# A change to a kernel

A Trainium2 kernel in raw Bass. Each change is traced through the code before it is run; then its result is given, and at the end why.

## The inputs

From the reference program:

~~~python
kernel_name = 'mk_decoder_preln_d1_seqx_r4_0e5453'
~~~

The reference program's inputs, by name, type and shape:

~~~text
x: float32 [8, 512, 256]
ctx_1024: float32 [8, 512, 256]
L0_attn_W_A: float32 [16, 256]
L0_attn_W_V: float32 [256, 256]
L0_attn_W_O: float32 [256, 256]
L0_attn_b_O: float32 [256]
L0_xattn_WK: float32 [256, 256]
L0_xattn_WV: float32 [256, 256]
L0_xattn_WQ: float32 [256, 256]
L0_ffn_router_w: float32 [256, 16]
L0_ffn_wg_r: float32 [16, 256, 64]
L0_ffn_wu_r: float32 [16, 256, 64]
L0_ffn_wd_r: float32 [16, 64, 256]
L0_ffn_wg_s: float32 [2, 256, 128]
L0_ffn_wu_s: float32 [2, 256, 128]
L0_ffn_wd_s: float32 [2, 128, 256]
~~~

## The kernel

This version passes the check below. Parts that the changes do not touch are left out, as marked.

~~~python
from contextlib import ExitStack
import concourse.bass as bass
from concourse import mybir
P = 128
ALU = mybir.AluOpType
ACT = mybir.ActivationFunctionType
AX = mybir.AxisListType
F32 = mybir.dt.float32
F16 = mybir.dt.float16
BF16 = mybir.dt.bfloat16
U32 = mybir.dt.uint32
I32 = mybir.dt.int32
B, S, E = 8, 512, 256
H, D = 16, 16
NE, MR = 16, 64
C = S // P
K2 = E // P
NSH = 2
PAIRS = NE * MR // P
MID = NSH + PAIRS
# ... lines 21 to 45 left out
CONTEXT_IN = {2: 6, 3: 7}
LATE_AFTER = {5: (2,), 6: (3,), 7: (4, 5), 8: (6, 7), 9: (8, 9)}
UNITS = 4
class Signal:
    def __init__(self, sem, per_round, before=0):
        self.sem, self.per_round, self.before = sem, per_round, before
    def at(self, n, count):
        return n * self.per_round + (count + self.before)
class Banks:
# ... lines 55 to 59 left out
        self.ready, self.taken = Signal(ready, n, n), Signal(taken, n, n)
    def bank(self, use):
        return self.banks[self.order.index(use) % 2]
    def is_ready(self, it, use):
        return self.ready.at(it, self.order.index(use) + 1)
    def was_ready(self, it, use):
        return self.ready.at(it, self.order.index(use) + 1 - len(self.order))
    def is_taken(self, it, use):
        return self.taken.at(it, self.order.index(use) + 1)
    def is_free(self, it, use):
        return self.taken.at(it, self.order.index(use) - 1)
    def reach(self, eng, signal, it, use=None):
        key = (id(eng), signal is self.ready)
        at = self.reached.get(key, 0)
        to = len(self.order) if use is None else self.order.index(use)
        if to > at:
            eng.wait_ge(signal.sem, signal.at(it, at))
            eng.sem_inc(signal.sem, to - at)
# ... lines 78 to 83 left out
    def begin(self, eng, signal, use):
        eng.sem_inc(signal.sem, self.order.index(use))
# ... lines 86 to 90 left out
def decoder_layer(nc, x, xr, ctxT, wa, wv, wo, bo, wq, wk, wvx, rw, gu_s, wd_s, gu_r, wd_r, out):
    with ExitStack() as ctx:
# ... lines 93 to 98 left out
        def sig(name, per_batch, before=0):
            return Signal(sem(name), per_batch, before)
# ... lines 101 to 107 left out
        w_r = sb("w_r", [P, 2, K2, NE], F16)
# ... lines 109 to 135 left out
        cT = sb("cT", [P, 2, K2, S], F16)
# ... lines 137 to 142 left out
        h2 = sb("h2", [P, C, E])
# ... lines 144 to 151 left out
        h3 = sb("h3", [P, C, E])
        x_out = sb("x_out", [P, C, E])
        h3T = sb("h3T", [P, 2, K2, S], F16)
# ... lines 155 to 203 left out
        staged, at = {}, 0
# ... lines 205 to 226 left out
        turned = Banks(TURNED, [bank(f"turned{k}") for k in range(2)], sem("turned_ready"), sem("turned_taken"))
        score = Banks(SCORE, [bank(f"score{k}") for k in range(2)], sem("score_ready"), sem("score_taken"))
        rows = Banks(ROWS, [bank(f"rows{k}") for k in range(2)], sem("rows_ready"), sem("rows_taken"))
# ... lines 230 to 244 left out
        held = {eng.engine: sem(f"held_{n}") for n, eng in (("dve", nc.vector), ("pool", nc.gpsimd), ("sp", nc.sync))}
        x_loaded = sig("x_loaded", 16)
        xb_loaded = sig("xb_loaded", 16)
        c_loaded = [sem(f"c_loaded{n}") for n in range(B)]
        ctx_stored = [sem(f"ctx_stored{n}") for n in range(B)]
# ... lines 250 to 258 left out
        h_ready = [sig(f"h_ready{n}", 1 if n == 1 else 2, 1) for n in range(3)]
# ... lines 260 to 268 left out
        ctx_ready = sig("ctx_ready", UNITS)
        ctx_hi = sig("ctx_hi", UNITS)
        ctx_taken = sig("ctx_taken", UNITS)
        h1T_hi = sig("h1T_hi", 2)
        h1p_hi = sig("h1p_hi", 1)
        h1p_split = sig("h1p_split", 1)
# ... lines 275 to 280 stand in the diff
        z_summed = sig("z_summed", 1)
        z_hi = sig("z_hi", 1)
        z_split = sig("z_split", 1)
# ... lines 284 to 306 left out
        tanh_done = sig("tanh_done", MID)
        opened = sig("opened", PAIRS - 1)
        gated_done = sig("gated_done", MID)
        mid_hi = sig("mid_hi", MID)
        mid_split = sig("mid_split", MID, MID)
        y_ready = sig("y_ready", 2)
        y_taken = sig("y_taken", 2, 4)
        def hold(eng, signal, value):
            eng.wait_ge(signal.sem, value)
            eng.sem_inc(held[eng.engine], 1)
        def one_group(b):
            return isinstance(b, int) and b < 2
        def mix_sum(q):
            return h2[:].rearrange("p c e -> p (c e)").rearrange("p (g c e) -> p g c e", g=K2, c=C)[
                :, q // 2, :, P // 2 * (q % 2):P // 2 * (q % 2) + P // 2]
        def mix_sums(g):
            return h2[:].rearrange("p c e -> p (c e)").rearrange("p (g n) -> p g n", g=K2)[:, g]
# ... lines 324 to 329 left out
        def parts(t, *index):
            return [t[(slice(None), a, *index)] for a in range(2)]
        def iterations(eng, iteration, finish, start=1):
            if start <= 0:
                iteration(0, True, False, False, True)
            if start <= 1:
# ... lines 336 to 342 stand in the diff
            finish(B + 1, B - 1)
        def gate_slot(j, late):
            if late and j >= NSH:
                return toep_flat[:, 0:PAIRS * 2 * S].bitcast(F32)[:, (j - NSH) * S:(j - NSH + 1) * S]
            return gated[:, j % SLOTS]
        def mid_slot(j, half, late):
            if late and j >= NSH:
# ... lines 350 to 355 stand in the diff
            return (pairs[n][1][:, half, 2 * (u - K2):2 * (u - K2) + 2].rearrange("p c e -> p (c e)"), X_VX / X_W)
        block = ctx.enter_context(nc.Block())
        @block.sync
        def _(sp):
            def load_x(b, turned_in=None):
                if turned_in is not None:
                    sp.wait_ge(turned.ready.sem, turned.is_ready(turned_in, "h1.1"))
                elif not isinstance(b, int) or b > 0:
# ... lines 364 to 368 left out
                some = slice(2, C) if first else slice(0, C)
                sp.dma_start(x_in[:, some], rows_of[:, some]).then_inc(x_loaded.sem, 16)
            def load_residual(b):
                if not isinstance(b, int) or b > 0:
                    sp.wait_ge(rows.taken.sem, rows.is_taken(b, "o2"))
                sp.dma_start(x_bo[:], x[b].rearrange("(c p) e -> p c e", p=P)).then_inc(xb_loaded.sem, 16)
            def move_mix(b):
                for g in range(K2):
                    hold(sp, mix_split[g], mix_split[g].at(b - 1, 1))
                    sp.dma_start(mixT_by_k[:, g].rearrange("p a (c s) -> p (a c) s", s=P),
                                 mix[:, g].rearrange("p a c e -> p (a c e)"), transpose=True).then_inc(mixT_moved[g].sem, 16)
            def move_h1(b):
                sp.wait_ge(rows.ready.sem, rows.is_ready(b - 1, "v2"))
# ... lines 382 to 387 stand in the diff
                sp.dma_start(cT_ins[n], ctxT[n].rearrange("(k p) s -> p k s", p=P)).then_inc(c_loaded[n], 16)
            def store_context(n):
                sp.wait_ge(ctx_taken.sem, ctx_taken.at(n, UNITS))
# ... lines 391 to 393 left out
            def fetch_context(it, b):
                if isinstance(b, int):
                    sp.wait_ge(ctx_stored[b], 32)
                sp.wait_ge(turned.ready.sem, turned.is_ready(it, "p3"))
                sp.dma_start(qT[:].rearrange("p a k s -> p (a k s)"), q_dram[b]).then_inc(ctx_loaded.sem, 16)
                sp.dma_start(vx[:].rearrange("p a c e -> p (a c e)"), v_dram[b]).then_inc(ctx_loaded.sem, 16)
            def spread_comb(it, b):
                sp.wait_ge(turned.taken.sem, turned.is_taken(it, "combT"))
# ... lines 402 to 436 left out
            def iteration(it, f, m, d, n, c=None):
# ... lines 438 to 456 left out
                if f:
# ... lines 458 to 462 left out
                    for g in range(1 if m else 2):
                        heads = slice(0, H) if m else slice(H // 2 * g, H // 2 * g + H // 2)
# ... lines 465 to 483 left out
                    store_context(5)
                if c is not None:
# ... lines 486 to 495 stand in the diff
            iteration(0, True, False, False, True)
            iteration(1, True, True, False, True)
            sp.wait_ge(w_lo, len(pieces) - LATE_PIECES)
            iterations(sp, iteration, finish, 2)
            sp.wait_ge(y_stored.sem, y_stored.at(B, 16))
        @block.gpsimd
        def _(pool):
# ... lines 503 to 516 left out
            pool.sem_inc(mid_split.sem, MID)
            def reciprocal_deviation(b, n, half=0):
                some = slice(2 * half, 2 * half + 2) if n == 2 else slice(0, C)
                hold(pool, aggr_done[n], aggr_done[n].at(b, half + 1))
                pool.tensor_scalar(var_eps[n][:, some], mean_var[n][:, some, 1], EPS, X_H ** -2, ALU.add,
                                   ALU.mult).then_inc(eps_added[n].sem, 1)
                pool.wait_ge(eps_added[n].sem, eps_added[n].at(b, half + 1))
                pool.tensor_tensor(rstd[n][:, some], var_eps[n][:, some], minus_half[:, some],
                                   ALU.pow).then_inc(rstd_done[n].sem, 1)
            def part_mix(b, g):
                pool.wait_ge(mix_hi.sem, mix_hi.at(b - 1, g + 1))
                hi, lo = (mix[:, g, a].rearrange("p c e -> p (c e)") for a in range(2))
                pool.tensor_tensor(lo, mix_sums(g), hi, ALU.subtract).then_inc(mix_split[g].sem, 1)
# ... lines 530 to 534 left out
                pool.tensor_tensor(shift[:, 2:C], minus_mean[:, 2:C], rstd[1][:, 2:C], ALU.mult).then_inc(shift_made.sem, 1)
            def make_shift_x(b):
                pool.tensor_scalar(minus_mean_x[:], mean_var[0][:, :, 0], -1.0, None, ALU.mult).then_inc(mean_x_turned.sem, 1)
# ... lines 538 to 543 stand in the diff
                                   ALU.subtract).then_inc(mid_split.sem, 1)
            def finish(it, b):
                for j in range(MID):
# ... lines 547 to 553 left out
            def part_context_columns(n):
                for k in range(K2):
                    pool.wait_ge(c_hi.sem, c_hi.at(n, k + 1))
                    pool.tensor_tensor(cTs[n % 2][:, 1, k], cT_ins[n][:, k], cTs[n % 2][:, 0, k],
                                       ALU.subtract).then_inc(c_split.sem, 1)
            def iteration(it, f, m, d, n, c=None):
# ... lines 560 to 571 left out
                    part_context_columns(2)
                    part_context_columns(3)
                if m:
# ... lines 575 to 580 stand in the diff
                        part_context_columns(1)
                    if first and j in (0, 2):
                        part_context_columns(4 + j // 2)
# ... lines 584 to 591 left out
            for half in range(2):
                some = slice(2 * half, 2 * half + 2)
                aggr, eps, rstd_sem = half_x[2:] if not half else (aggr_done[0].sem, eps_added[0].sem, rstd_done[0].sem)
                pool.wait_ge(aggr, 1)
                pool.sem_inc(held[pool.engine], 1)
                pool.tensor_scalar(var_eps[0][:, some], mean_var[0][:, some, 1], EPS, X_H ** -2, ALU.add,
                                   ALU.mult).then_inc(eps, 1)
                pool.wait_ge(eps, 1)
                pool.tensor_tensor(rstd[0][:, some], var_eps[0][:, some], minus_half[:, some],
# ... lines 601 to 603 left out
        def _(act):
            act.sem_inc(y_stored.sem, 16)
            def part_weights(some):
                for i in some:
# ... lines 608 to 610 left out
                    act.activation(dst[:, 0, k, at], staged[name][:, k, at], ACT.Copy, scale=X_W).then_inc(w_hi, 1)
            def part_product():
                for k in range(K2):
                    act.wait_ge(qk_product, k + 1)
                    act.activation(w_qk[:, 0, k], wide[:, k, 0:E], ACT.Copy,
                                   scale=X_QK / (X_W * X_W * 16)).then_inc(qk_hi, 1)
            def part_turned(it, b, dst, hi, use):
                for k in range(K2):
                    act.wait_ge(turned.ready.sem, turned.is_ready(it, f"{use}.{k}"))
                    act.activation(dst[:, 0, k], turned.bank(f"{use}.{k}")[:], ACT.Copy).then_inc(hi.sem, 1)
            def part_h1(b):
                act.wait_ge(h_ready[0].sem, h_ready[0].at(b, 2))
                if not isinstance(b, int) or b > 3:
                    act.wait_ge(h1T_moved.sem, h1T_moved.at(b - 4, 16))
                act.activation(h1p[:, 0].rearrange("p k c e -> p c k e"), x_in[:].rearrange("p c (k e) -> p c k e", k=K2),
                               ACT.Copy).then_inc(h1p_hi.sem, 1)
            def normalise_x(b):
                act.wait_ge(shift_x_made.sem, shift_x_made.at(b, 1))
                for c in range(C):
                    last = act.activation(x_in[:, c], x_in[:, c], ACT.Identity, bias=shift_x[:, c:c + 1],
# ... lines 631 to 636 stand in the diff
                for c in (2, 3):
                    last = act.activation(h2[:, c], x_res[:, c], ACT.Identity, bias=shift[:, c:c + 1],
                                          scale=rstd[1][:, c:c + 1])
                last.then_inc(h2_normed.sem, 1)
            def take_first_mix(g):
                act.wait_ge(mix_ready.sem, mix_ready.at(0, g + 1))
                act.activation(h2[:, :, P * g:P * g + P], wide[:, g].rearrange("p (c e) -> p c e", c=C), ACT.Copy,
                               scale=X_MIX / (X_Z * X_V)).then_inc(mix_taken, 1)
# ... lines 645 to 650 stand in the diff
                    act.wait_ge(turned.ready.sem, turned.is_ready(it, f"mix.{q // 2}"))
                act.activation(mix_sum(q), quarter_part(q, 1), ACT.Copy,
                               scale=X_MIX / (X_Z * X_V)).then_inc(mix_rest.sem, 1)
            def take_mix(it, b, g):
                act.wait_ge(turned.taken.sem, turned.is_taken(it, f"mix.{g}"))
                act.wait_ge(mix_summed.sem, mix_summed.at(b - 1, g + 1))
                act.activation(mix[:, g, 0].rearrange("p c e -> p (c e)"), mix_sums(g), ACT.Copy).then_inc(mix_hi.sem, 1)
            def part_values(it, b, c):
                act.wait_ge(rows.ready.sem, rows.is_ready(it, f"v{c}"))
                act.activation(val[:, 0, c:c + 2].rearrange("p c e -> p (c e)"), rows.bank(f"v{c}")[:], ACT.Copy,
                               scale=X_V / (X_H * X_W)).then_inc(val_hi.sem, 1)
            def part_context_columns(n):
                act.wait_ge(c_loaded[n], 16)
                if n >= 2:
                    act.wait_ge(ctx_ready.sem, ctx_ready.at(n - 2, UNITS))
                for k in range(K2):
                    act.activation(cTs[n % 2][:, 0, k], cT_ins[n][:, k], ACT.Copy).then_inc(c_hi.sem, 1)
            def part_context(n, units):
                if n in SAME_PAIR and 0 in units:
                    act.wait_ge(ctx_stored[SAME_PAIR[n]], 32)
                for u in units:
                    act.wait_ge(ctx_ready.sem, ctx_ready.at(n, u + 1))
                    dst, scale = context_unit(n, u, 0)
                    act.activation(dst, wide[:, u % 2], ACT.Copy, scale=scale).then_inc(ctx_hi.sem, 1)
# ... lines 675 to 679 left out
            def part_prob(it, b, c):
                act.wait_ge(turned.ready.sem, turned.is_ready(it, f"pt{c}"))
# ... lines 682 to 684 left out
            def tanh(it, b, j, late=False):
                if not late or j < NSH:
                    act.wait_ge(mid_split.sem, mid_split.at(b, j + 1 - SLOTS))
                act.wait_ge(score.ready.sem, score.is_ready(it, f"g{j}"))
                act.activation(gate_slot(j, late), score.bank(f"g{j}")[:], ACT.Tanh,
                               scale=0.5 / (X_H * X_W)).then_inc(tanh_done.sem, 1)
            def part_mid(b, j, late=False):
                act.wait_ge(gated_done.sem, gated_done.at(b, j + 1))
                act.activation(mid_slot(j, 0, late), gate_slot(j, late), ACT.Copy).then_inc(mid_hi.sem, 1)
# ... lines 694 to 710 left out
            def part_z(b):
                if not isinstance(b, int) or b > 0:
                    act.wait_ge(z_stored.sem, z_stored.at(b, 0))
                act.wait_ge(score.taken.sem, score.is_taken(b, "z"))
                act.activation(z_parts[:, 0], z_exp[:], ACT.Copy, scale=z_rsum[:]).then_inc(z_hi.sem, 1)
            def keep_x(b):
                act.wait_ge(h_ready[2].sem, h_ready[2].at(b, 2))
                act.wait_ge(y_stored.sem, y_stored.at(b, 0))
                act.activation(x_out[:], x_res[:], ACT.Copy).then_inc(x_kept.sem, 1)
            def move_z(b):
                act.wait_ge(score.ready.sem, score.is_ready(b, "z"))
                act.wait_ge(z_split.sem, z_split.at(b - 1, 1))
                act.activation(z_exp[:], score.bank("z")[Z_SECOND:Z_SECOND + H, :], ACT.Copy).then_inc(z_moved.sem, 1)
# ... lines 724 to 728 left out
            def iteration(it, f, m, d, n, c=None):
# ... lines 730 to 776 left out
                for j in range(AHEAD):
                    if c is not None and j == 1:
                        part_context(c, range(UNITS))
# ... lines 780 to 794 left out
                if m:
                    part_turned(it, it - 1, h2T, h2T_hi, "h2")
                if first:
                    part_context(3, (1,))
                if m:
# ... lines 800 to 809 stand in the diff
                        act.wait_ge(ctx_stored[1], 32)
                    if m and j < C + AHEAD:
                        part_prob(it, it - 1, j - AHEAD)
# ... lines 813 to 820 left out
                        part_context_columns(4)
                    if first and j in CONTEXT_AT:
                        k, units = CONTEXT_AT[j]
# ... lines 824 to 833 stand in the diff
                    part_mid(it - 2, MID - 1)
                if n and d:
                    move_z(it + 1)
                    z_powers(it + 1)
                elif n:
                    part_turned(it, it + 1, h1T, h1T_hi, "h1")
            part_weights(range(2))
            part_turned(-1, 0, h1T, h1T_hi, "h1")
# ... lines 842 to 850 left out
        def _(dve):
# ... lines 852 to 854 left out
            for n in range(3):
                dve.sem_inc(h_ready[n].sem, 1)
            dve.sem_inc(y_taken.sem, 4)
            def part_weights(some):
                for i in some:
# ... lines 860 to 862 left out
                    dve.scalar_tensor_tensor(dst[:, 1, k, at], staged[name][:, k, at], X_W, dst[:, 0, k, at],
                                             ALU.mult, ALU.subtract).then_inc(w_lo, 1)
            def part_product():
                for k in range(K2):
                    dve.wait_ge(qk_hi, k + 1)
                    dve.scalar_tensor_tensor(w_qk[:, 1, k], wide[:, k, 0:E], X_QK / (X_W * X_W * 16), w_qk[:, 0, k],
                                             ALU.mult, ALU.subtract).then_inc(qk_lo, 1)
# ... lines 870 to 873 left out
            def aggregate(b, n, last, half=0):
                last.then_inc(stats_done[n].sem, 1)
                hold(dve, stats_done[n], stats_done[n].at(b, half + 1))
                for c in range(2 * half, 2 * half + 2) if n == 2 else range(C):
# ... lines 878 to 884 stand in the diff
                    last = dve.tensor_scalar(dst[:, c], src[:, c], mean_var[n][:, c, 0:1], rstd[n][:, c:c + 1],
                                             ALU.subtract, ALU.mult)
                    if c % 2:
                        last.then_inc(h_ready[n].sem, 1)
            def part_turned(it, b, dst, hi, use):
                for k in range(K2):
                    turned.take(dve, it, f"{use}.{k}")
                    dve.wait_ge(hi.sem, hi.at(b, k + 1))
                    dve.tensor_tensor(dst[:, 1, k], turned.bank(f"{use}.{k}")[:], dst[:, 0, k],
                                      ALU.subtract).then_inc(turned.taken.sem, 1)
            def part_h1(b):
                dve.wait_ge(h1p_hi.sem, h1p_hi.at(b - 3, 1))
                hi, lo = (h1p[:, a].rearrange("p k c e -> p c k e") for a in range(2))
                dve.tensor_tensor(lo, x_in[:].rearrange("p c (k e) -> p c k e", k=K2), hi,
                                  ALU.subtract).then_inc(h1p_split.sem, 1)
# ... lines 900 to 905 left out
            def part_mix(b, g):
                dve.wait_ge(mix_hi.sem, mix_hi.at(b - 1, g + 1))
                hi, lo = (mix[:, g, a].rearrange("p c e -> p (c e)") for a in range(2))
                dve.tensor_tensor(lo, mix_sums(g), hi, ALU.subtract).then_inc(mix_split[g].sem, 1)
            def z_max(b):
                score.take(dve, b, "z")
                if one_group(b):
                    dve.wait_ge(score.ready.sem, score.is_ready(b, "z"))
# ... lines 914 to 925 left out
            def part_values(it, b, c):
                rows.take(dve, it, f"v{c}")
                dve.wait_ge(val_hi.sem, val_hi.at(b, c // 2 + 1))
                dve.scalar_tensor_tensor(val[:, 1, c:c + 2].rearrange("p c e -> p (c e)"), rows.bank(f"v{c}")[:],
                                         X_V / (X_H * X_W), val[:, 0, c:c + 2].rearrange("p c e -> p (c e)"),
                                         ALU.mult, ALU.subtract).then_inc(rows.taken.sem, 1)
            def part_context(n, units):
                for u in units:
# ... lines 934 to 936 left out
                    dve.scalar_tensor_tensor(lo, wide[:, u % 2], scale, hi, ALU.mult,
                                             ALU.subtract).then_inc(ctx_taken.sem, 1)
            def score_max(it, b, c):
                score.take(dve, it, f"s{c}")
                dve.wait_ge(score.ready.sem, score.is_ready(it, f"s{c}"))
# ... lines 942 to 952 left out
            def part_prob(it, b, c):
# ... lines 954 to 956 left out
                dve.scalar_tensor_tensor(probT[:, 1, c % 2, 0:n], turned.bank(f"pt{c}")[:, 0:n], X_P,
                                         probT[:, 0, c % 2, 0:n], ALU.mult, ALU.subtract).then_inc(turned.taken.sem, 1)
            def attended(it, c):
                turned.take(dve, it, f"p{c}")
                dve.wait_ge(score.taken.sem, score.is_taken(it, f"s{c}"))
                dve.wait_ge(turned.ready.sem, turned.is_ready(it, f"p{c}"))
                dve.scalar_tensor_tensor(x_res[:, c], turned.bank(f"p{c}")[:, 0:E], s_rsum[:, c:c + 1], x_res[:, c],
                                         ALU.mult, ALU.add).then_inc(turned.taken.sem, 1)
            def open_gate(it, b, j, late=False):
# ... lines 966 to 971 left out
                dve.wait_ge(score.taken.sem, score.is_taken(it, f"g{j}"))
# ... lines 973 to 976 left out
            def pass_gate(it, b, j, late=False):
# ... lines 978 to 980 left out
                dve.wait_ge(rows.ready.sem, rows.is_ready(it, f"u{j}"))
# ... lines 982 to 988 left out
                dve.wait_ge(rows.taken.sem, rows.is_taken(it, f"u{j}"))
                dve.sem_inc(gated_done.sem, 1)
            def weigh_gate(it, b, j, late=False):
                loaded = comb_loaded[2 * (j - NSH) // PAIRS]
                dve.wait_ge(loaded.sem, loaded.at(b, 32))
                dve.wait_ge(rows.taken.sem, rows.is_taken(it, f"u{j}"))
# ... lines 995 to 1022 left out
            def route_top(it, b):
                rows.take(dve, it, "logit")
                dve.wait_ge(rows.ready.sem, rows.is_ready(it, "logit"))
# ... lines 1026 to 1031 left out
            def route_rest(b):
# ... lines 1033 to 1036 left out
                dve.tensor_tensor(e2_in[:], top[:, :, 1], top[:, :, 0], ALU.subtract).then_inc(shifted.sem, 1)
                dve.tensor_tensor(l_shift[:], logit[:], top[:, :, 0:1].to_broadcast([P, C, NE]),
                                  ALU.subtract).then_inc(shifted.sem, 1)
# ... lines 1040 to 1046 left out
            def part_z(b):
                dve.wait_ge(z_hi.sem, z_hi.at(b, 1))
                dve.scalar_tensor_tensor(z_parts[:, 1], z_exp[:], z_rsum[:], z_parts[:, 0], ALU.mult,
                                         ALU.subtract).then_inc(z_split.sem, 1)
# ... lines 1051 to 1074 left out
            def take_comb(it):
                turned.take(dve, it, "combT")
                dve.wait_ge(turned.ready.sem, turned.is_ready(it, "combT"))
# ... lines 1078 to 1084 left out
            def iteration(it, f, m, d, n, c=None):
# ... lines 1086 to 1137 left out
                if m:
                    dve.wait_ge(x_biased.sem, x_biased.at(it - 1, 1))
                    dve.wait_ge(x_kept.sem, x_kept.at(it - 2, 1))
                    for k in range(0, C, 2):
                        rows.take(dve, it, f"o{k}")
                        dve.wait_ge(rows.ready.sem, rows.is_ready(it, f"o{k}"))
# ... lines 1144 to 1179 left out
                for j in range(AHEAD, MID):
# ... lines 1181 to 1185 left out
                    if m and at == C:
# ... lines 1187 to 1191 left out
                        normalise(it - 1, it, 2, x_res, h3)
# ... lines 1193 to 1198 left out
                    if m:
                        if 0 <= at - 1 < C - 1:
                            attended(it, at - 1)
                        if 0 <= at - 2 < C - 2:
                            hold(dve, turned.taken, turned.is_taken(it, f"p{at - 2}"))
# ... lines 1204 to 1218 left out
                if not d:
                    for banks in (score, rows):
# ... lines 1221 to 1228 stand in the diff
                    score.reach(dve, score.taken, it)
                    z_max(it + 1)
                elif n:
                    part_turned(it, it + 1, h1T, h1T_hi, "h1")
# ... lines 1233 to 1236 left out
                if d and not (isinstance(it, int) and it == B):
                    add_y(it - 2)
            for half in range(2):
                loaded, stats_sem, aggr = half_x[0:3] if not half else (x_loaded.sem, stats_done[0].sem, aggr_done[0].sem)
                dve.wait_ge(loaded, 16)
                statistics(0, x_in, range(2 * half, 2 * half + 2)).then_inc(stats_sem, 1)
                dve.wait_ge(stats_sem, 1)
                dve.sem_inc(held[dve.engine], 1)
                for c in range(2 * half, 2 * half + 2):
                    last = dve.bn_aggr(mean_var[0][:, c], stats[0][:, c])
                last.then_inc(aggr, 1)
            for half in range(2):
                dve.wait_ge(rstd_done[0].sem if half else half_x[4], 1)
                for c in range(2 * half, 2 * half + 2):
                    last = dve.tensor_scalar(x_in[:, c], x_in[:, c], mean_var[0][:, c, 0:1], rstd[0][:, c:c + 1],
                                             ALU.subtract, ALU.mult)
                last.then_inc(h_ready[0].sem, 1)
            part_weights(range(2))
            part_turned(-1, 0, h1T, h1T_hi, "h1")
# ... lines 1256 to 1266 left out
        def _(pe):
# ... lines 1268 to 1278 left out
            def turn_halves(it, use, src, made, b, second=None):
                pe.wait_ge(turned.taken.sem, turned.is_free(it, f"{use}.1"))
                turned.fill(pe, it, f"{use}.0")
                turned.reached[(id(pe), True)] = turned.order.index(f"{use}.1") + 1
                for c in range(C):
                    if c % 2 == 0:
                        if second and c:
                            pe.wait_ge(second.sem, second.at(b, 1))
                        else:
                            pe.wait_ge(made.sem, made.at(b, c // 2 + 1))
                    for k in range(K2):
                        last = pe.transpose(turned.bank(f"{use}.{k}")[:, P * c:P * c + P], src[:, c, P * k:P * k + P],
                                            ident[:])
                        if c == C - 1:
                            last.then_inc(turned.ready.sem, 1)
# ... lines 1294 to 1301 left out
            def project_mix(it, first):
                for use in ("o0", "o2"):
                    rows.fill(pe, it, use)
                    for k in range(K2):
                        if use == "o0" and first:
                            pe.wait_ge(turned.taken.sem, turned.is_taken(it, f"mix.{k}"))
                        elif use == "o0":
                            pe.wait_ge(mixT_moved[k].sem, mixT_moved[k].at(it - 2, 16))
                        for c in range(2):
                            at = P * (int(use[-1]) + c)
                            last = three_passes(pe, rows.bank(use)[:, E * c:E * c + E], parts(mixT, k, slice(at, at + P)),
                                                parts(w_o, k, slice(None)), start=(k == 0 and c == 0), stop=(k == K2 - 1),
                                                skip_group_check=True)
                    last.then_inc(rows.ready.sem, 1)
            def context(n, units):
                if 0 in units:
                    pe.wait_ge(c_split.sem, c_split.at(n, K2))
                for u in units:
                    if ctx_taken.at(n, u - 1) > 0:
                        pe.wait_ge(ctx_taken.sem, ctx_taken.at(n, u - 1))
                    for c in range(2):
                        for k in range(K2):
                            if u < K2:
                                if c:
                                    continue
                                last = three_passes(pe, wide[:, u], parts(w_qk, k, slice(P * u, P * u + P)),
                                                    parts(cTs[n % 2], k, slice(None)), start=(k == 0),
                                                    stop=(k == K2 - 1))
                            else:
                                at = P * (2 * (u - K2) + c)
                                last = three_passes(pe, wide[:, u % 2, E * c:E * c + E],
                                                    parts(cTs[n % 2], k, slice(at, at + P)),
                                                    parts(w_vx, k, slice(None)), start=(k == 0), stop=(k == K2 - 1))
# ... lines 1335 to 1345 stand in the diff
                score.fill(pe, b, "z")
                if one_group(b):
                    for k in range(K2):
                        last = three_passes(pe, score.bank("z")[0:H, :], parts(w_a, k, slice(None)),
                                            parts(h1T, k, slice(None)), start=(k == 0), stop=(k == K2 - 1))
                    last.then_inc(score.ready.sem, 1)
                    return
                (hi, lo), (h_hi, h_lo) = parts(w_a), parts(h1T)
# ... lines 1354 to 1360 left out
            def toeplitz(it, b, g):
# ... lines 1362 to 1364 left out
                elif first or g == 0:
                    pe.wait_ge(toep_loaded.sem, toep_loaded.at(b, 32))
                if g == 0:
                    pe.wait_ge(rows.taken.sem, rows.is_taken(it - 1, "v2"))
# ... lines 1369 to 1377 left out
            def toeplitz_quarter(it, b, q):
                if q == 0:
                    pe.wait_ge(toep_loaded.sem, toep_loaded.at(b, 32))
                    pe.wait_ge(rows.taken.sem, rows.is_taken(it - 1, "v2"))
# ... lines 1382 to 1395 left out
            def scores(it, c):
# ... lines 1397 to 1399 left out
                for k in range(K2):
                    three_passes(pe, to[:, 0:n], parts(qT, k, slice(P * c, P * c + P)), parts(h2T, k, slice(0, n)),
# ... lines 1402 to 1411 left out
            def attend(it, c):
                turned.fill(pe, it, f"p{c}")
                pe.wait_ge(turned.taken.sem, turned.is_taken(it, f"pt{c}"))
                for t in range(c + 1):
                    last = three_passes(pe, turned.bank(f"p{c}")[:, 0:E], parts(probT, c % 2, slice(P * t, P * t + P)),
                                        parts(vx, t, slice(None)), start=(t == 0), stop=(t == c))
                last.then_inc(turned.ready.sem, 1)
            def gate_up(it, j, late=False, some=slice(None)):
                halves = ((0, score, f"g{j}"), (P, rows, f"u{j}"))
                for at, banks, use in halves[::-1] if j == AHEAD and not late else halves[some]:
                    banks.fill(pe, it, use)
# ... lines 1423 to 1429 stand in the diff
                pe.wait_ge(weighed.sem, weighed.at(it - 2, 11))
                for c in range(C):
                    last = pe.transpose(turned.bank("combT")[0:NE, P * c:P * c + P], comb[:, c], ident[:])
                last.then_inc(turned.ready.sem, 1)
            def down(b, j, late=False):
                pe.wait_ge(mid_split.sem, mid_split.at(b, j + 1))
                halves = [mid_slot(j, a, late) for a in range(2)]
                for c in range(C):
                    last = three_passes(pe, wide[:, c // 2, E * (c % 2):E * (c % 2) + E],
                                        [half[:, P * c:P * c + P] for half in halves], parts(w_d, j, slice(None)),
                                        start=(j == 0 and c % 2 == 0), stop=(j == MID - 1), skip_group_check=True)
                    if j == MID - 1 and c % 2:
# ... lines 1442 to 1461 left out
            def iteration(it, f, m, d, n, c=None):
# ... lines 1463 to 1465 left out
                if f and m and (not d or c == 6):
                    pe.wait_ge(turned.taken.sem, turned.is_taken(it - 1, "h1.1"))
                    z_product(it)
                if m:
                    if first:
                        pe.wait_ge(ctx_taken.sem, ctx_taken.at(1, 2))
                    else:
                        pe.wait_ge(ctx_taken.sem, ctx_taken.at(5 if c == 6 else 6 if c == 7 else B - 1, UNITS))
# ... lines 1474 to 1507 left out
                if d:
                    gate_up(it, 1, some=slice(0 if f else 1, 2))
                if d and m:
                    if c is not None:
                        pe.wait_ge(ctx_taken.sem, ctx_taken.at(c, UNITS))
                    down(it - 2, 0)
                if d:
                    gate_up(it, 2, some=slice(0, 1))
                if first:
                    context(2, range(UNITS))
                    context(3, (0,))
                if m:
                    turn_halves(it, "h2", h2, h_ready[1], it - 1, h2_normed)
                if d:
                    gate_up(it, 2, some=slice(1, 2))
# ... lines 1523 to 1526 left out
                if m:
                    pe.wait_ge(ctx_loaded.sem, ctx_loaded.at(it - 1, 0))
                    if first:
                        pe.wait_ge(ctx_taken.sem, ctx_taken.at(0, UNITS))
                    pe.wait_ge(turned.taken.sem, turned.is_taken(it, "h2.1"))
                    scores(it, 0)
                    scores(it, 1)
                if c == 6:
                    pe.wait_ge(w_lo, len(pieces))
# ... lines 1536 to 1542 stand in the diff
                    if m:
                        at = j - AHEAD
                        if at < C:
# ... lines 1546 to 1558 left out
                    if d and (C + 1 if m else AHEAD) < j < MID - 1:
                        down(it - 2, j - 2)
                if m and not d:
                    turn_halves(it, "h3", h3, h_ready[2], it - 1)
                if first:
                    context(5, (3,))
                if d and m:
                    down(it - 2, MID - 3)
# ... lines 1567 to 1570 left out
                elif n:
                    pe.wait_ge(h_ready[0].sem, h_ready[0].at(it + 1, 2))
# ... lines 1573 to 1579 left out
                if d:
                    down(it - 2, MID - 1)
# ... lines 1582 to 1586 left out
                elif not n:
# ... lines 1588 to 1591 left out
            turn_halves(-1, "h1", x_in, h_ready[0], 0)
            turned.reach(pe, turned.ready, -1)
            pe.wait_ge(w_lo, 1)
            pe.wait_ge(turned.taken.sem, turned.is_taken(-1, "h1.1"))
            z_product(0)
            pe.wait_ge(w_lo, EARLY)
            for n in range(K2):
                for k in range(K2):
                    last = three_passes(pe, wide[:, n, 0:E], parts(w_q, k, slice(P * n, P * n + P)),
                                        parts(w_k, k, slice(None)), start=(k == 0), stop=(k == K2 - 1))
                last.then_inc(qk_product, 1)
            iteration(0, True, False, False, True)
            iteration(1, True, True, False, True)
# ... lines 1605 to 1611 stand in the diff
            finish(B + 1, B - 1)
def kernel(x, ctx_1024, L0_attn_W_A, L0_attn_W_V, L0_attn_W_O, L0_attn_b_O, L0_xattn_WK, L0_xattn_WV,
# ... lines 1614 to 1622 left out
    arrays = {
        "x": np.asarray(x),
        "xr": np.ascontiguousarray(np.asarray(x).reshape(B, C, P, E)[:, :, ::-1].reshape(B, S, E)),
# ... lines 1626 to 1646 left out
~~~

## The check

Each version is built for the chip and then run in the instruction-level simulator with its race detector on. The run must end, and the outputs must be finite and agree with the reference within bounds. A version can fail by a data race, a semaphore race, a deadlock, NaN or inf, wrong values, a read of memory that it has not written, or a refusal by the build. The simulator fills memory that was never written with NaN and refuses most reads of bytes that still belong to an earlier tile.

## Change 1, to the kernel above

~~~diff
--- before.py
+++ after.py
@@ -275,6 +275,9 @@
         h1T_moved = sig("h1T_moved", 16)
         h2T_hi = sig("h2T_hi", 2)
         h3T_hi = sig("h3T_hi", 2)
+        h3_hi = sig("h3_hi", 2, -2)
+        h3_split = sig("h3_split", 2, -2)
+        h3T_moved = sig("h3T_moved", 32, -32)
         z_moved = sig("z_moved", 1, -2)
         z_maxed = sig("z_maxed", 2)
         z_exped = sig("z_exped", 1)
@@ -336,7 +339,7 @@
                 iteration(1, True, True, False, True)
             for it, c in CONTEXT_IN.items():
                 iteration(it, True, True, True, True, c)
-            with eng.Fori(2 + len(CONTEXT_IN), B - 1) as it:
+            for it in range(2 + len(CONTEXT_IN), B - 1):
                 iteration(it, True, True, True, True)
             iteration(B - 1, True, True, True, False)
             iteration(B, False, True, True, False)
@@ -350,6 +353,13 @@
                 at = PAIRS * 2 * S + ((j - NSH) * 2 + half) * S
                 return toep_flat[:, at:at + S]
             return mid[:, half, j % SLOTS]
+        def h3_moved(it):
+            return 2 <= it < B
+        def h3T_of(it):
+            return h3T if it % 2 else cT
+        def h3_rows(a):
+            return h2[:].rearrange("p c e -> p (c e)").bitcast(F16).rearrange("p (a k c e) -> p a c k e", a=2, k=K2, c=C)[
+                :, a]
         def context_unit(n, u, half):
             if u < K2:
                 return pairs[n][0][:, half, u], X_Q / X_QK
@@ -382,6 +392,15 @@
                 hold(sp, h1p_split, h1p_split.at(b - 3, 1))
                 sp.dma_start(h1T[:].rearrange("p a k (c s) -> p (a k c) s", s=P),
                              h1p[:].rearrange("p a k c e -> p (a k c e)"), transpose=True).then_inc(h1T_moved.sem, 16)
+            def move_h3(it, b):
+                if it == 2:
+                    sp.wait_ge(ctx_taken.sem, ctx_taken.at(6, UNITS))
+                sp.wait_ge(rows.ready.sem, rows.is_ready(it - 1, f"u{MID - 1}"))
+                parts_of = h2[:].rearrange("p c e -> p (c e)").bitcast(F16).rearrange("p (a n) -> p a n", a=2)
+                for a, made in enumerate((h3_hi, h3_split)):
+                    hold(sp, made, made.at(b, 2))
+                    sp.dma_start(h3T_of(it)[:, a].rearrange("p k (c s) -> p (k c) s", s=P), parts_of[:, a],
+                                 transpose=True).then_inc(h3T_moved.sem, 16)
             def load_context(n):
                 if n >= 2:
                     sp.wait_ge(c_split.sem, c_split.at(n - 2 if n < B - 1 else n - 1, K2))
@@ -486,10 +505,12 @@
                     store_context(c)
                     if c + 1 < B:
                         load_context(c + 1)
+                if n and d:
+                    move_h1(it + 1)
                 if f and m:
                     fetch_context(it, it)
-                if n and d:
-                    move_h1(it + 1)
+                if h3_moved(it):
+                    move_h3(it, it - 1)
                 if d:
                     sp.wait_ge(y_taken.sem, y_taken.at(it - 2, 2))
                     sp.dma_start(out[it - 2].rearrange("(c p) e -> p c e", p=P), x_out[:]).then_inc(y_stored.sem, 16)
@@ -538,6 +559,11 @@
                 pool.wait_ge(mean_x_turned.sem, mean_x_turned.at(b, 1))
                 pool.wait_ge(rstd_done[0].sem, rstd_done[0].at(b, 1))
                 pool.tensor_tensor(shift_x[:], minus_mean_x[:], rstd[0][:], ALU.mult).then_inc(shift_x_made.sem, 1)
+            def part_h3(b, half):
+                pool.wait_ge(h3_hi.sem, h3_hi.at(b, half + 1))
+                some = slice(2 * half, 2 * half + 2)
+                pool.tensor_tensor(h3_rows(1)[:, some], h3[:, some].rearrange("p c (k e) -> p c k e", k=K2),
+                                   h3_rows(0)[:, some], ALU.subtract).then_inc(h3_split.sem, 1)
             def part_mid(b, j, late=False):
                 pool.wait_ge(mid_hi.sem, mid_hi.at(b, j + 1))
                 pool.tensor_tensor(mid_slot(j, 1, late), gate_slot(j, late), mid_slot(j, 0, late),
@@ -575,6 +601,8 @@
                     reciprocal_deviation(it - 1, 1)
                     make_shift(it - 1)
                 for j in range(MID):
+                    if h3_moved(it) and j in (MID - 3, MID - 2):
+                        part_h3(it - 1, j - (MID - 3))
                     if d and j:
                         part_mid(it - 2, j)
                     if f and not m and j == 2:
@@ -631,6 +659,11 @@
                                           scale=rstd[0][:, c:c + 1])
                     if c % 2:
                         last.then_inc(h_ready[0].sem, 1)
+            def part_h3(b, half):
+                act.wait_ge(h_ready[2].sem, h_ready[2].at(b, half + 1))
+                some = slice(2 * half, 2 * half + 2)
+                act.activation(h3_rows(0)[:, some], h3[:, some].rearrange("p c (k e) -> p c k e", k=K2),
+                               ACT.Copy).then_inc(h3_hi.sem, 1)
             def normalise_last(b, it):
                 act.wait_ge(shift_made.sem, shift_made.at(b, 1))
                 act.wait_ge(turned.ready.sem, turned.was_ready(it, "h2.1"))
@@ -645,6 +678,8 @@
             def take_rest(it, b, q):
                 if q == 0:
                     act.wait_ge(turned.ready.sem, turned.was_ready(it, "h2.1"))
+                    if h3_moved(it - 1):
+                        act.wait_ge(h3T_moved.sem, h3T_moved.at(it - 2, 32))
                 if q % 2:
                     act.wait_ge(mix_ready.sem, mix_ready.at(b, q // 2 + 1))
                 else:
@@ -800,10 +835,14 @@
                     exp_scores(it, it - 1, 0)
                     exp_scores(it, it - 1, 1)
                 for j in range(AHEAD, MID):
+                    if h3_moved(it) and j == MID - 2:
+                        part_h3(it - 1, 0)
                     if d and j < MID - 1:
                         part_mid(it - 2, j - 1)
                     if d:
                         tanh(it, it - 2, j)
+                    if h3_moved(it) and j == MID - 2:
+                        part_h3(it - 1, 1)
                     if d and j == MID - 1:
                         part_mid(it - 2, j - 1)
                     if first and j == AHEAD:
@@ -824,10 +863,8 @@
                         part_context(k, units)
                     if first and j == AHEAD + 1:
                         part_context_columns(5)
-                if d and m:
-                    act.wait_ge(rows.ready.sem, rows.is_ready(it, f"u{MID - 1}"))
-                if m:
-                    part_turned(it, it - 1, h3T, h3T_hi, "h3")
+                if m and not h3_moved(it):
+                    part_turned(it, it - 1, h3T_of(it), h3T_hi, "h3")
                 if first:
                     part_context(5, (3,))
                 if d:
@@ -878,7 +915,9 @@
                     last = dve.bn_aggr(mean_var[n][:, c], stats[n][:, c])
                 last.then_inc(aggr_done[n].sem, 1)
             def normalise(b, it, n, src, dst, half=0):
-                if n and not half:
+                if n == 2 and not half and h3_moved(it - 1):
+                    dve.wait_ge(h3_split.sem, h3_split.at(b, 0))
+                elif n and not half:
                     dve.wait_ge(turned.ready.sem, turned.was_ready(it, f"h{n + 1}.1"))
                 dve.wait_ge(rstd_done[n].sem, rstd_done[n].at(b, half + 1))
                 for c in range(2 * half, 2 * half + 2) if n else range(C):
@@ -1221,8 +1260,8 @@
                         banks.reach(dve, banks.taken, it)
                 else:
                     rows.reach(dve, rows.taken, it)
-                if m:
-                    part_turned(it, it - 1, h3T, h3T_hi, "h3")
+                if m and not h3_moved(it):
+                    part_turned(it, it - 1, h3T_of(it), h3T_hi, "h3")
                 if first:
                     part_context(5, (3,))
                 if n and d:
@@ -1335,11 +1374,14 @@
                     last.then_inc(ctx_ready.sem, 1)
             def logits(it):
                 rows.fill(pe, it, "logit")
-                pe.wait_ge(turned.taken.sem, turned.is_taken(it - 1, "h3.1"))
+                if h3_moved(it - 1):
+                    pe.wait_ge(h3T_moved.sem, h3T_moved.at(it - 2, 32))
+                else:
+                    pe.wait_ge(turned.taken.sem, turned.is_taken(it - 1, "h3.1"))
                 for q in range(C):
                     for k in range(K2):
                         last = three_passes(pe, rows.bank("logit")[:, NE * q:NE * q + NE],
-                                            parts(h3T, k, slice(P * q, P * q + P)), parts(w_r, k, slice(None)),
+                                            parts(h3T_of(it - 1), k, slice(P * q, P * q + P)), parts(w_r, k, slice(None)),
                                             start=(k == 0), stop=(k == K2 - 1))
                 last.then_inc(rows.ready.sem, 1)
             def z_product(b):
@@ -1423,7 +1465,7 @@
                     for k in range(K2):
                         last = three_passes(pe, banks.bank(use)[:],
                                             parts(w_gu, k, slice(2 * P * j + at, 2 * P * j + at + P)),
-                                            parts(h3T, k, slice(None)), start=(k == 0), stop=(k == K2 - 1))
+                                            parts(h3T_of(it - 1), k, slice(None)), start=(k == 0), stop=(k == K2 - 1))
                     last.then_inc(banks.ready.sem, 1)
             def turn_comb(it):
                 turned.fill(pe, it, "combT")
@@ -1536,7 +1578,8 @@
                 for j in range(AHEAD, MID):
                     if d and m and j == MID - 1:
                         gate_up(it, j, some=slice(0, 1))
-                        turn_halves(it, "h3", h3, h_ready[2], it - 1)
+                        if not h3_moved(it):
+                            turn_halves(it, "h3", h3, h_ready[2], it - 1)
                         gate_up(it, j, some=slice(1, 2))
                     elif d:
                         gate_up(it, j)
@@ -1605,7 +1648,7 @@
             pe.wait_ge(w_lo, len(pieces) - LATE_PIECES)
             for it, c in CONTEXT_IN.items():
                 iteration(it, True, True, True, True, c)
-            with pe.Fori(2 + len(CONTEXT_IN), B - 1) as it:
+            for it in range(2 + len(CONTEXT_IN), B - 1):
                 iteration(it, True, True, True, True)
             iteration(B - 1, True, True, True, False)
             iteration(B, False, True, True, False)
~~~

### Trace

1. The hunks in order.
- Signals: new `h3_hi` and `h3_split` (2 per batch, offset -2) and `h3T_moved` (32 per batch, offset -32). `h3T_hi = sig("h3T_hi", 2)` stays as context.
- `iterations`, and the PE's own copy: the `Fori` over 4..6 becomes a Python loop.
- Helpers: `h3_moved(it)` is true for it 2..7. `h3T_of(it)` is `h3T` for odd it and `cT` for even it. `h3_rows(a)` is an fp16 view of `h2`.
- SP: `move_h3` issues two DMA transposes from `h2` into `h3T_of(it)`; `move_h1` moves ahead of `fetch_context`.
- Pool: `part_h3` at j 7 and 8 writes the low half into `h2`.
- ACT: `part_h3` at j 8 writes the high half; `take_rest` gains a wait on `h3T_moved`; the `u9` wait goes; `part_turned` for h3 runs only when not moved.
- DVE: `normalise` for n = 2 waits on `h3_split`; `part_turned` for h3 runs only when not moved.
- PE: `logits` and `gate_up` read `h3T_of(it - 1)`; `logits` waits on `h3T_moved` after a moved trip; `turn_halves` of h3 is conditional.

2. Constants: `MID` = 2 + 16*64/128 = 10, C = 4, K2 = 2, B = 8. `AHEAD` is in lines left out.

3. Do the shapes fit? `h2` holds 4*256 fp32 = 4096 bytes per partition, and 2*2*4*128 fp16 is also 4096 bytes. Each DMA takes a source row of 1024 fp16, ordered (k c e), into `p (k c) s` = [128, 8, 128]. Element e of block (k, c) becomes partition e at column c*128+p, the layout `part_turned` gave. The dtype is 2-byte and the destination is SBUF. The DMA is issued from SP like `move_mix` and `move_h1`; the Trainium skill's DMA page asks that transposes from different streams be serialized, and all three printed transpose users are on SP's stream.

4. New counts. For it = 2, b = 1: `h3_hi.at(1, 1)` = 2+1-2 = 1 and `at(1, 2)` = 2; the low half is alike. `h3T_moved.at(1, 32)` = 32+32-32 = 32, which two DMAs of 16 reach. For it = 7, b = 6: `h3T_moved.at(6, 32)` = 192 = 6 trips * 32. `normalise` at it = 3 has b = 2, and `h3_split.at(2, 0)` = 2, both halves of b = 1. At it = 8 it is `at(7, 0)` = 12, both halves of b = 6. The new signals count correctly.

5. Could a later DMA pair meet PE's wait of 32? The DMAs of it = 3 need `h3_hi.at(2, 1)` or more. ACT raises that only at j = 8, after `tanh(3, 1, 7)` has waited for g7 of trip 3, whose matmul reads the moved tile. Where `logits` is called is left out; if it precedes those gates, as its wait is needed for them, PE's wait is already past.

6. Is `h2` free when ACT writes the high half? ACT's `part_turned(it, it - 1, h2T, ...)` earlier in the trip waits for `h2.0` and `h2.1`, incremented by the last transposes, and matmuls complete in program order. Pool follows through `h3_hi`. The next printed writer, `take_rest` at q = 0, waits `h3T_moved.at(it - 2, 32)`, so both DMA reads have landed. Call sites and DVE's sum lines are left out.

7. Destination reuse. `move_h3(3)` writes `h3T`, last read by the gates of trip 2 (`h3T_of(1)`); it waits `rows.is_ready(2, "u9")`, and u9 is the last reader on PE. `move_h3(2)` writes `cT` after `ctx_taken.at(6, UNITS)` = 28. The makeup of `cTs` is left out; with `cT` as the even buffer, context 6 is its last user.

8. The removed ACT wait on `u9` guarded `h3T` against gates of the same trip. At it = 8 ACT now writes `cT` while the gates of trip 8 read `h3T`. The old readers of `cT` are the gates of trip 7, which precede on PE the `g` matmuls of trip 8 that ACT's `tanh` waits for. That wait is not needed.

9. ACT and Pool order for a moved trip. ACT: h3 half 0, mid 7, tanh 8, h3 half 1, tanh 9, mid 8, mid 9. Pool: h3 half 0, mid 7, h3 half 1, mid 8, mid 9. The two agree. Pool's `reciprocal_deviation(..., 2, half)` must come before these waits; its place is left out, so this is not decided here.

10. Skipped h3 uses of `turned`. `reach` adds the missing increments when a later use comes, so the bank counters can catch up. Is there a like catch-up for the other counter of the turned path, `h3T_hi`? Only ACT's `part_turned` increments it: `...ACT.Copy).then_inc(hi.sem, 1)`, twice a call. DVE waits `hi.at(b, k + 1)`.

11. Run `h3T_hi` by hand. It = 1, b = 0: ACT brings it to 1 and 2, DVE waits for `at(0, 1)` = 1 and `at(0, 2)` = 2. It = 2..7: `if m and not h3_moved(it)` is false on both engines, so nothing is added; ACT's `part_h3` raises `h3_hi`, another semaphore. It = 8: `h3_moved(8)` is `2 <= 8 < 8`, false, and `iteration(B, False, True, True, False)` has m true, so ACT and DVE call `part_turned(8, 7, cT, h3T_hi, "h3")`. ACT raises the count to 3, then 4. DVE waits for `at(7, 1)` = 7*2 + 1 + 0 = 15.

12. Can anything else supply the missing 12? Before the change eight calls gave 16, exactly `at(7, 2)`, so unseen extra increments would already have made the waits early. The diff adds no `sem_inc` on `h3T_hi`, and its declaration keeps per-batch 2 and offset 0. The `h1T_hi` path has no such gap, since its batches 0, 1, 2 are consecutive. The count stops at 4 against 15.

13. What follows: DVE never subtracts the low half of h3 for batch 7 and never increments `turned.taken` for it. PE's `logits(9)` waits `turned.is_taken(8, "h3.1")`, and SP's final `y_stored.at(B, 16)` is not reached.

14. Weighing. The `h2` alias and the DMA reuse close on printed waits, and the orders in left-out lines stay open without a shown fault. The wait in trip 8 is unmet on every schedule. The forecast is a hang: DVE held at `h3T_hi` >= 15 with only 4 increments ever made.

Verdict before the run: it deadlocks (chance of passing: 4 in 100).

### Result

The version deadlocked.

~~~text
DeadlockException: Deadlock detected!
simulate(): machine quiescent with 54 timeline(s) still parked — deadlock:
  core 0 I-1920: parked on SemWait { wait: SyncWait { sync_type: semaphore, id: 218, ant_name: Some("shifted"), wait_mode: sem_ge_imm, wait_value: Some(16), wait_reg: None }, receive_overhead_ns: 8 }
  core 0 I-380: parked on SemWait { wait: SyncWait { sync_type: semaphore, id: 230, ant_name: Some("y_taken"), wait_mode: sem_ge_imm, wait_value: Some(18), wait_reg: None }, receive_overhead_ns: 0 }
  core 0 I-4267: parked on SemWait { wait: SyncWait { sync_type: semaphore, id: 188, ant_name: Some("h3T_hi"), wait_mode: sem_ge_imm, wait_value: Some(15), wait_reg: None }, receive_overhead_ns: 7 }
  core 0 I-888: parked on SemWait { wait: SyncWait { sync_type: semaphore, id: 227, ant_name: Some("mid_hi"), wait_mode: sem_ge_imm, wait_value: Some(71), wait_reg: None }, receive_overhead_ns: 35 }
[cut]
~~~

## Trying a fix

Step 11 found it: the message's `h3T_hi` wait of 15 is DVE's `hi.at(7, 1)`, while the kernel makes only 4 increments. The repair numbers DVE's two `part_turned` calls for h3 as 0 and 1; ACT's version ignores `b`, so only DVE changes.

~~~diff
--- before.py
+++ after.py
@@ -1262,5 +1262,5 @@
                     rows.reach(dve, rows.taken, it)
                 if m and not h3_moved(it):
-                    part_turned(it, it - 1, h3T_of(it), h3T_hi, "h3")
+                    part_turned(it, min(it - 1, 1), h3T_of(it), h3T_hi, "h3")
                 if first:
                     part_context(5, (3,))
~~~

DVE now waits for 1 and 2 in trip 1, then 3 and 4 in trip 8, exactly what ACT supplies. The bank use still follows `it`, and every trip is a Python integer. No buffer or semaphore is added. The remaining risk is a fault in trips 8 and 9 or in an order resting on left-out lines, such as the `h2` alias, hidden by the hang. A pass is more likely than not. Chance of passing: 83 in 100.

The patched version passed the check.

The pass confirms that DVE's waits for 3 and 4 in trip 8 are met and that no further fault lay behind the hang in the simulator; the patched version was not run on a chip. The patch cures the fault, adds no order and gives up no part of the change. Its `min(it - 1, 1)` holds where the unmoved trips are trip 1 and one later trip: a further unmoved trip would need its own number.

## Why change 1 failed

The rule comes from the code: a wait value worked out from a batch number counts the increments of every batch before it, save those that the signal's offset takes off, and it is reachable only if they are made. The offsets of `h3_hi`, `h3_split` and `h3T_moved` take off batch 0, which is not moved; `h3T_hi` kept the offset 0 and lost the increments of batches 1 to 6. Before the change ACT's `part_turned` ran for h3 in each trip from 1 to 8, so the batch number equalled the number of earlier calls. A chip would hang too; the Trainium skill's page on debugging hangs names unsatisfiable semaphore waits as a cause.

The trace in hindsight. Steps 11 and 12 decided it. Recounted, these figures hold too: `h3T_moved.at(6, 32)` = 6*32 + 32 - 32 = 192, `ctx_taken.at(6, UNITS)` = 6*4 + 4 = 28, and `h3_split.at(7, 0)` = 14 - 2 = 12. Step 10's "Only ACT's `part_turned` increments it" holds in the printed lines. Steps 5, 6, 7 and 9 left points open on omitted lines: where `logits` is called, DVE's sum lines, the makeup of `cTs`, and the place of Pool's `reciprocal_deviation`. The patched version keeps all of these, so under the simulator they raised no fault.

To carry over. When a change skips a producer and its consumer for some loop trips, recount every per-batch semaphore that the skipped producer incremented at the first later trip that still waits by batch number.
